# Moving per-chunk normalisation and half of the row-swap DMAs to the scalar engine, with image statistics aggregated in two stages and border sums rescheduled

A Trainium2 kernel in raw Bass, reviewed for correctness before it was run.

## The reference

~~~python
import numpy as np
import jax
import jax.numpy as jnp
def _softmax(x, axis=-1):
    return jax.nn.softmax(x, axis=axis)
def _gelu(x):
    return jax.nn.gelu(x, approximate=True)
def _silu(x):
    return jax.nn.silu(x)
def _sigmoid(x):
    return jax.nn.sigmoid(x)
def _layernorm(x, axis=-1, eps=1e-5):
    m = jnp.mean(x, axis=axis, keepdims=True)
    v = jnp.var(x, axis=axis, keepdims=True)
    return (x - m) / jnp.sqrt(v + eps)
def _scatter_add(tgt, idx, src, axis=0):
    return tgt.at[idx].add(src)
def _segment_sum(src, seg, n):
    return jax.ops.segment_sum(src, seg, n)
kernel_name = 'mk_conv_preact_d2_conv_nchw64_8ecc4f'
def setup_inputs(seed: int = 0):
    np.random.seed(seed)
    _w = jnp.asarray
    def _rec_inputs():
        import jax
        import jax.numpy as jnp
        _gk = jax.random.key(seed)
        x = -0.000125 + 0.9999 * jax.random.normal(jax.random.fold_in(_gk, 1), (8, 64, 256, 256), jnp.float32)
        return x
    x = _rec_inputs()
    def _L0_conv_setup():
        import jax, jax.numpy as jnp
        import numpy as np
        from jax import lax
        KERNEL = 3
        STRIDE = 1
        PADDING = 1
        DILATION = 1
        key = jax.random.key(seed)
        k1, k2, k3, k4, k5 = jax.random.split(key, 5)
        B, C, H, W = (8, 64, 256, 256)
        x = jax.random.normal(k1, (B, C, H, W), dtype=jnp.float32)
        depthwise_weights = jax.random.normal(k2, (C, 1, KERNEL, KERNEL), dtype=jnp.float32)
        pointwise_weights = jax.random.normal(k3, (C, C, 1, 1), dtype=jnp.float32)
        attention_weights = jax.random.normal(k4, (C, C), dtype=jnp.float32)
        global_attention_weight = jax.random.normal(k5, (C, C), dtype=jnp.float32)
        return {'x': x, 'depthwise_weights': depthwise_weights, 'pointwise_weights': pointwise_weights, 'attention_weights': attention_weights, 'global_attention_weight': global_attention_weight}
    _L0_conv_all = _L0_conv_setup()
    _L0_conv_in = {k: v for k, v in _L0_conv_all.items() if k in ('depthwise_weights', 'pointwise_weights', 'attention_weights', 'global_attention_weight', )}
    del _L0_conv_all
    def _L1_conv_setup():
        import jax, jax.numpy as jnp
        import numpy as np
        from jax import lax
        B, CIN, COUT, K, H, W = (32, 64, 64, 3, 160, 160)
        STRIDE, PAD = (1, 1)
        key = jax.random.key(seed)
        kx, kw = jax.random.split(key)
        x = jax.random.normal(kx, (B, CIN, H, W), dtype=jnp.float32)
        fan_in, fan_out = (CIN * K * K, COUT * K * K)
        std = float(np.sqrt(2.0 / (fan_in + fan_out)))
        w = jax.random.normal(kw, (COUT, CIN, K, K), dtype=jnp.float32) * std
        return {'x': x, 'w': w}
    _L1_conv_all = _L1_conv_setup()
    _L1_conv_in = {k: v for k, v in _L1_conv_all.items() if k in ('w', )}
    del _L1_conv_all
    return {
        "x": x,
        "L0_conv_depthwise_weights": _L0_conv_in["depthwise_weights"],
        "L0_conv_pointwise_weights": _L0_conv_in["pointwise_weights"],
        "L0_conv_attention_weights": _L0_conv_in["attention_weights"],
        "L0_conv_global_attention_weight": _L0_conv_in["global_attention_weight"],
        "L1_conv_w": _L1_conv_in["w"],
    }
def reference(x, L0_conv_depthwise_weights, L0_conv_pointwise_weights, L0_conv_attention_weights, L0_conv_global_attention_weight, L1_conv_w):
    import jax
    import jax.numpy as jnp
    def _L0_conv_ref(x, depthwise_weights, pointwise_weights, attention_weights, global_attention_weight):
        import jax, jax.numpy as jnp
        import numpy as np
        from jax import lax
        KERNEL = 3
        STRIDE = 1
        PADDING = 1
        DILATION = 1
        C = x.shape[1]
        dw = lax.conv_general_dilated(x, depthwise_weights, window_strides=(STRIDE, STRIDE), padding=[(PADDING, PADDING), (PADDING, PADDING)], rhs_dilation=(DILATION, DILATION), feature_group_count=C, dimension_numbers=('NCHW', 'OIHW', 'NCHW'))
        A = jax.nn.softmax(attention_weights, axis=1)
        att = jnp.einsum('cd,bdhw->bchw', A, dw)
        pw = jnp.einsum('kc,bchw->bkhw', pointwise_weights[:, :, 0, 0], att)
        G = jax.nn.softmax(global_attention_weight, axis=1)
        out = jnp.einsum('cd,bdhw->bchw', G, pw)
        return out
    def _L1_conv_ref(x, w):
        import jax, jax.numpy as jnp
        import numpy as np
        from jax import lax
        B, CIN, COUT, K, H, W = (32, 64, 64, 3, 160, 160)
        STRIDE, PAD = (1, 1)
        xb = jnp.sign(x)
        wc = jnp.clip(w, -1.0, 1.0)
        mean_val = jnp.mean(jnp.abs(wc), axis=(1, 2, 3), keepdims=True)
        bw = jnp.sign(wc) * mean_val
        out = lax.conv_general_dilated(xb, bw, window_strides=(STRIDE, STRIDE), padding=((PAD, PAD), (PAD, PAD)), dimension_numbers=('NCHW', 'OIHW', 'NCHW'))
        return out
    def _gn(v, G=32, eps=1e-5):
        B_, C_, H_, W_ = v.shape
        g = v.reshape(B_, G, C_ // G, H_, W_)
        m = jnp.mean(g, axis=(2, 3, 4), keepdims=True)
        s = jnp.var(g, axis=(2, 3, 4), keepdims=True)
        return ((g - m) / jnp.sqrt(s + eps)).reshape(v.shape)
    def _ln_c(v, eps=1e-6):
        m = jnp.mean(v, axis=1, keepdims=True)
        s = jnp.var(v, axis=1, keepdims=True)
        return (v - m) / jnp.sqrt(s + eps)
    def _ln_t(v, eps=1e-5):
        m = jnp.mean(v, axis=-1, keepdims=True)
        s = jnp.var(v, axis=-1, keepdims=True)
        return (v - m) / jnp.sqrt(s + eps)
    def _to_tokens(v):
        B_, C_, H_, W_ = v.shape
        return v.reshape(B_, C_, H_ * W_).transpose(0, 2, 1)
    def _from_tokens(t, like):
        B_, C_, H_, W_ = like.shape
        return t.transpose(0, 2, 1).reshape(B_, C_, H_, W_)
    x = x + _L0_conv_ref(_gn(x), L0_conv_depthwise_weights, L0_conv_pointwise_weights, L0_conv_attention_weights, L0_conv_global_attention_weight)
    x = x + _L1_conv_ref(_gn(x), L1_conv_w)
    return x
_drawn_inputs = setup_inputs
def setup_inputs(seed=0):
    import zlib
    import numpy as np
    out = dict(_drawn_inputs(seed))
    spreads = {}
    factors = {}
    for name, (base, spread) in spreads.items():
        noise = np.random.default_rng([zlib.crc32(name.encode()), seed]).standard_normal(out[name].shape)
        drawn = base * np.exp(spread * noise) if base else spread * noise
        out[name] = jnp.asarray(drawn.astype(out[name].dtype))
    for name, factor in factors.items():
        out[name] = (out[name] * factor).astype(out[name].dtype)
    return out
~~~

## The kernel before

This version passed the check below.

Parts that the change does not touch are left out, as marked.

~~~python
from contextlib import ExitStack
import concourse.bass as bass
import numpy as np
from concourse import mybir
F32 = mybir.dt.float32
F16 = mybir.dt.float16
I16 = mybir.dt.int16
I32 = mybir.dt.int32
ALU = mybir.AluOpType
ACT = mybir.ActivationFunctionType
AX = mybir.AxisListType
RMAX = bass.bass_isa.ReduceOp.max
ds = bass.ds
C = 64
G = 4
RING = 41
LAG = 3
BEFORE = 34
SLOTS = 13
PLACES = 16
PIECES = 16
EPS = 1e-5
PACK = 1536.0
MAGIC = 12582912.0
XSCALE = 64.0
WEXP = 2.0 ** 13
PSCALE = 2.0 ** 12
# ... lines 28 to 35 left out
def conv_preact(nc, x, att, gatt, pwT, dw, w1T, w1n, ident, same_group, members, out):
    NB, _, H, W = x.shape
    NP = H // 2
    NC = NP // G
    NH = NC // 2
    HW = W // 2
    PW = W + 2
    HPW = HW + 2
    CE = G * W
    NPIECE = NC // PIECES if NC % PIECES == 0 else 1
    NPIECES = NC // NPIECE
    assert NC == 32
    xv = x.rearrange("b c (s r) w -> b r c s w", r=2)
    ov = out.rearrange("b c (s r) w -> b r c s w", r=2)
    def place(img, i):
        return (img * NC + i) % RING * CE
    def taken(img, ch):
        at = place(img, ch.i)
        first = 0 if ch.at(0) else 1
        if ch.at(NC - 1):
            return [(at + W, 1, G - 1)]
        after = place(img, ch.i + 1)
        if after == at + CE:
            return [(at + first * W, first, G + 1 - first)]
        return [(at + first * W, first, G - first), (after, G, 1)]
    def kept(ch):
        if ch.at(0):
            return [(G * ch.z, 0, 1), (G * ch.z + 1, 1, G)]
        return [(G * ch.z + 1, 1, G - 1 if ch.at(NC - 1) else G)]
    def again(ch):
        return [(0, G, 1)] if ch.z == 2 and not ch.at(NC - 1) else []
    def packed(ch):
        if ch.at(0):
            return [(0, 0, 1), (1, 1, G)]
        if ch.q < 3:
            return [(G * ch.q + 1, 1, G)]
        return [(G * ch.q + 1, 1, G - 1)] + ([] if ch.at(NC - 1) else [(0, G, 1)])
    def shared(ch):
        return G - 1 if ch.at(NC - 1) else G
    def together(ch):
        return [(0, 0, G + 1)] if ch.at(0) else kept(ch) + again(ch)
    def swaps(ch):
        return ([(G * ch.z, 0, 1)] if ch.at(0) else []) + [(G * ch.z + 1, 1, shared(ch))] + again(ch)
    def xh_count(n):
        return 32 * sum(len(swaps(Chunk(m))) for m in range(n % 2, n + 1, 2) if m > 0)
    def buf(ch, j):
        return 2 * G - 1 if j == 0 else G * ch.par + j - 1
    ALL = NB * NC
    def parts_at(t):
        return range(NC, NC + 3) if t == 0 else range(t + BEFORE, t + BEFORE + 1)
    AGGR_STEP, SCALE_STEP = NC - 3, NC - 2
    with ExitStack() as ctx:
        def sb(name, shape, dt):
            return ctx.enter_context(nc.sbuf_tensor(name, shape, dt))
        def sem(name):
            return ctx.enter_context(nc.semaphore(name))
        psA = ctx.enter_context(nc.psum_tensor("psA", [128, 2, CE], F32))
        psB = ctx.enter_context(nc.psum_tensor("psB", [128, 2, CE // 2], F32))
        psL = ctx.enter_context(nc.psum_tensor("psL", [128, 2, CE // 2], F32))
        psP = psL[:, 1, :]
        ring = sb("ring", [128, RING * CE], F32)
        xc = sb("xc", [128, G + 1, W], F32)
        xn = sb("xn", [128, 2 * G, PW], F16)
        xh = sb("xh", [128, SLOTS, PW], F16)
        xl = sb("xl", [128, SLOTS, PW], F16)
        sg = sb("sg", [128, G + 1, PW], F16)
# ... lines 102 to 108 left out
        W1 = sb("W1", [128, 3, 3, C], F16)
        bnt = sb("bnt", [128, 2 * NC, 6], F32)
        colp = sb("colp", [128, 2, NC], F32)
        smalls = sb("smalls", [128, 90], F32)
        sums = smalls[:, 0:12].rearrange("p (a k) -> p a k", a=2)
# ... lines 114 to 116 left out
        small = smalls[0:C, 58:66].rearrange("p (a k) -> p a k", a=2)
        wst, aggr = smalls[:, 40:48], smalls[:, 48:50]
        aggr4 = smalls[:, 50:58].rearrange("p (a k) -> p a k", a=2)
        st4 = smalls[:, 58:66].rearrange("p (a k) -> p a k", a=2)
        st, columns = smalls[:, 66:78], smalls[:, 78:89]
        MG = sb("MG", [128, 128], F32)
# ... lines 123 to 134 left out
        MT = nflat[:, 3 * C:4 * C]
        U2, soft = (nflat[0:C, k * C:(k + 2) * C].rearrange("p (a c) -> p a c", a=2) for k in (4, 6))
        GG = nflat[0:C, 8 * C:10 * C]
# ... lines 138 to 148 left out
        chain = sem("vector_chain")
        stats_chain = sem("stats_chain")
        pz = sem("pool_zeroed")
        exps = sem("exps")
# ... lines 153 to 164 left out
        gg_rdy = sem("gg_ready")
        bn_done = sem("bn_done")
        xc_rdy = sem("xc_ready")
        xn_rdy = sem("xhigh_plain_ready")
        xh_rdy = sem("xhigh_ready")
        xh_in = [sem("xhigh_swapped_even"), sem("xhigh_swapped_odd")]
        right_rdy = sem("right_signs_scaled")
        xh_first = sem("xhigh_first_ready")
        xl_rdy = sem("xlow_ready")
        a_mm = sem("a_products")
        a_post = sem("a_added")
        straight_left = sem("straight_left_bank")
        cross_left = sem("crossing_left_bank")
        sign_left = sem("crossing_left_signs")
        products_done = sem("products_done")
        sums_done = sem("shared_products_done")
        sh_rdy = sem("row_sums_high_ready")
        pf_rdy = sem("shared_result_ready")
        norm_rdy = sem("normalisation_ready")
        lo_rdy = sem("low_weights_ready")
        border_rdy = sem("border_ready")
        prep_done = sem("preparation_done")
        avg_rdy = sem("avg_ready")
        mean1_rdy = sem("mean1_ready")
        sg_rdy = sem("signs_ready")
        pk_rdy = sem("packed_ready")
        b_mm = sem("b_products")
        rnd_rdy = sem("rounded_ready")
        suma_rdy = sem("suma_ready")
        y_rdy = sem("y_ready")
        aggr_rdy = sem("aggr_ready")
        gath_rdy = sem("stats_gathered")
        var_rdy = sem("var_ready")
        sqrt_rdy = sem("sqrt_ready")
        LO, HI = (0, C), (C, 128)
# ... lines 200 to 203 left out
        def _(sp):
            def load_chunk(g):
                img, i = divmod(g, NC)
                if g >= NC + 2:
                    sp.wait_ge(ld[g % 2], 32 * (ld_count(g) - 1))
                if g >= RING:
                    sp.wait_ge(stored[(g - RING) % 2], 32 * ((g - RING) // 2 + 1))
                elif g == RING - 1:
                    sp.wait_ge(prep_done, 1)
                    sp.wait_ge(w_rdy, 3)
                at = place(img, i)
                for r in range(2):
                    sp.dma_start(ring[64 * r:64 * r + 64, at:at + CE],
                                 xv[img, r, :, i * G:i * G + G, :]).then_inc(ld[g % 2], 16)
            def swap_high(n):
                ch = Chunk(n)
                sp.wait_ge(xn_rdy, n + 1)
                if n >= 2:
                    sp.wait_ge(products_done, n - 1)
                for (i0, i1), (o0, o1) in ((LO, HI), (HI, LO)):
                    for slot, j, rows in swaps(ch):
                        k = buf(ch, j)
                        sp.dma_start(xh[o0:o1, slot:slot + rows, :],
                                     xn[i0:i1, k:k + rows, :]).then_inc(xh_in[n % 2], 16)
            def store_chunk(g):
                img, i = divmod(g, NC)
                sp.wait_ge(y_rdy, g + 1)
                if g >= 2:
                    sp.wait_ge(stored[g % 2], 32 * (g // 2))
                at = place(img, i)
                for r in range(2):
                    sp.dma_start(ov[img, r, :, i * G:i * G + G, :],
                                 ring[64 * r:64 * r + 64, at:at + CE]).then_inc(stored[g % 2], 16)
            for p in range(NPIECES):
                lo, hi = p * NPIECE, (p + 1) * NPIECE
                sp.dma_start(ring[0:64, lo * CE:hi * CE], xv[0, 0, :, lo * G:hi * G, :]).then_inc(piece_in[p], 16)
            sp.wait_ge(piece_in[NPIECES - 3], 32)
            for g in range(NC, RING):
                load_chunk(g)
            for t in range(ALL):
                if t + 1 < ALL:
                    swap_high(t + 1)
                if RING <= t + RING - LAG - 3 < ALL:
                    load_chunk(t + RING - LAG - 3)
                if t > LAG:
                    store_chunk(t - LAG - 1)
            for g in range(ALL - LAG - 1, ALL):
                store_chunk(g)
            for g in (ALL - 2, ALL - 1):
                sp.wait_ge(stored[g % 2], 32 * (g // 2 + 1))
        @block.gpsimd
        def _(pool):
# ... lines 256 to 260 left out
            for edge in (0, PW - 1):
                nc.gpsimd.memset(xh[:, :, edge:edge + 1], 0.0).then_inc(pz, 1)
                nc.gpsimd.memset(xl[:, :, edge:edge + 1], 0.0).then_inc(pz, 1)
            nc.gpsimd.memset(magic[:], MAGIC).then_inc(pz, 1)
# ... lines 265 to 277 left out
            for edge in (0, PW - 1):
                nc.gpsimd.memset(sg[:, :, edge:edge + 1], 0.0).then_inc(pz, 1)
                nc.gpsimd.memset(xn[:, :, edge:edge + 1], 0.0).then_inc(pz, 1)
            def low_part(n):
                ch = Chunk(n)
                pool.wait_ge(xn_rdy, n + 1)
                for slot, j, rows in kept(ch) + again(ch):
                    k = buf(ch, j)
                    ins = nc.gpsimd.tensor_tensor(xl[:, slot:slot + rows, 1:W + 1], xc[:, j:j + rows],
                                                  xn[:, k:k + rows, 1:W + 1], ALU.subtract)
                ins.then_inc(xl_rdy, 1)
            def pack(n):
                pool.wait_ge(right_rdy, n + 1)
# ... lines 291 to 303 left out
        def _(act):
# ... lines 305 to 310 left out
            for k in range(2):
                act.wait_ge(chain, 4)
                nc.scalar.activation(expd[:, k, :], attx[:, k, :], ACT.Exp, bias=small[:, k, 1:2],
                                     accum_out=small[:, k, 2:3]).then_inc(exps, 1)
            load_pieces(6, 10)
            act.wait_ge(w1_in, 16 * 4)
            nc.scalar.activation(w1s, w1t, ACT.Sign).then_inc(w1sign, 1)
            act.wait_ge(exps, 2)
            nc.scalar.activation(early[0:C, :], small[:, 1, 2:3], ACT.Sqrt)
            act.wait_ge(w1sign, 1)
            for (p0, p1), rows in ((LO, (1, 0, 2)), (HI, (2, 1, 0))):
                for k, dy in enumerate(rows):
                    ins = nc.scalar.activation(W1[p0:p1, :, k, :], w1s[p0:p1, 3 * dy:3 * dy + 3, :], ACT.Copy)
            ins.then_inc(w_rdy, 1)
            load_pieces(10, 12)
            act.wait_ge(mt_rdy, 1)
            for (p0, p1), rows in ((LO, (2, 1, 0)), (HI, (0, 1, 2))):
                for k, dy in enumerate(rows):
                    for dx in range(3):
                        ins = nc.scalar.activation(W0f[p0:p1, dx, k, :], MT[p0:p1, :], ACT.Copy,
                                                   scale=dwt[p0:p1, 3 * dy + dx:3 * dy + dx + 1])
                if p0 == 0:
                    load_pieces(12, 14)
            ins.then_inc(w0_blocks, 1)
            act.wait_ge(w0_blocks, 1)
            nc.scalar.activation(W0t, W0f, ACT.Abs).then_inc(abs_rdy, 1)
            load_pieces(14, NPIECES)
            act.wait_ge(scale_rdy, 1)
            nc.scalar.activation(W0t, W0f, ACT.Copy, scale=wst[:, 5:6]).then_inc(w0_rdy, 1)
            nc.scalar.activation(W0h[:], W0f, ACT.Copy, scale=wst[:, 5:6]).then_inc(w0_rdy, 1)
            for p0, p1 in (LO, HI):
                ins = nc.scalar.activation(idw[p0:p1, :], idt, ACT.Copy, scale=PSCALE)
            ins.then_inc(w_rdy, 1)
            act.wait_ge(pz, 15)
            def high_part(n):
                ch = Chunk(n)
                act.wait_ge(xc_rdy, n + 1)
                if n == 0:
                    nc.scalar.activation(xh[C:128, 0:G + 1, 1:W + 1], xc[0:C], ACT.Copy).then_inc(xh_rdy, 1)
                    return
                if n >= 2:
                    act.wait_ge(products_done, n - 1)
                    act.wait_ge(xl_rdy, n - 1)
                    act.wait_ge(sh_rdy, n - 1)
                if n > 1 and ch.at(1):
                    act.wait_ge(xh_in[0], xh_count(n - 1))
                for slot, j, rows in kept(ch):
                    k = buf(ch, j)
                    ins = nc.scalar.activation(xn[:, k:k + rows, 1:W + 1], xc[:, j:j + rows], ACT.Copy)
                ins.then_inc(xn_rdy, 1)
            def signs(n):
                img, i = divmod(n, NC)
                ch = Chunk(n)
                if ch.at(0):
                    act.wait_ge(mean1_rdy, img + 1)
                act.wait_ge(a_post, n + 1 if ch.at(NC - 1) else n + 2)
                if n > 0:
                    act.wait_ge(pk_rdy, n)
                pieces = taken(img, ch)
                if ch.at(0):
                    at, _, rows = pieces[0]
                    pieces = [(at, 0, 1), (at + W, 1, rows - 1)] + pieces[1:]
                for at, j, rows in pieces:
                    ins = nc.scalar.activation(sg[:, j:j + rows, 1:W + 1], ring[:, at:at + rows * W], ACT.Sign,
                                               bias=nmean1[img % 2][:, 0:1])
                ins.then_inc(sg_rdy, 1)
                if n >= 3:
                    act.wait_ge(b_mm, n - 2)
                act.wait_ge(sg_rdy, n + 1)
                for slot, j, rows in packed(ch):
                    ins = nc.scalar.activation(pk[:, slot:slot + rows], sg[:, j:j + rows, HW:PW], ACT.Copy,
                                               scale=PACK)
                ins.then_inc(right_rdy, 1)
            def keep_shared(n):
                act.wait_ge(sums_done, n + 1)
                if n > 0:
                    act.wait_ge(a_mm, n)
                at = 2 * n % 4 * W
                nc.scalar.activation(pf[:, at:at + 2 * W], psP, ACT.Copy, scale=1.0 / PSCALE).then_inc(pf_rdy, 1)
            def round_b(n):
                act.wait_ge(b_mm, n + 1)
                if n >= 1:
                    act.wait_ge(y_rdy, n)
                nc.scalar.activation(rnd[:], psB[:, n % 2], ACT.Identity, bias=magic[:, 0:1],
                                     scale=1.0 / PACK).then_inc(rnd_rdy, 1)
            def square_root(img):
                act.wait_ge(var_rdy, img + 1)
                nc.scalar.activation(st[:, 6:7], st[:, 5:6], ACT.Sqrt).then_inc(sqrt_rdy, 1)
            square_root(0)
            high_part(0)
            for t in range(ALL):
                if t + 1 < ALL:
                    high_part(t + 1)
                if t % NC == SCALE_STEP and t // NC + 1 < NB:
                    square_root(t // NC + 1)
                if t + 1 >= LAG:
                    signs(t + 1 - LAG)
                keep_shared(t)
                if t >= LAG:
                    round_b(t - LAG)
            for g in range(ALL + 1 - LAG, ALL):
                signs(g)
            for g in range(ALL - LAG, ALL):
                round_b(g)
        @block.tensor
        def _(pe):
            pe.wait_ge(w_in, 16 * 6)
            pe.wait_ge(gt_rdy, 1)
            pe.matmul(psL[0:C, 0, 0:C], soft[:, 1, :], idt, start=True, stop=True)
            pe.matmul(psB[0:C, 0, 0:C], pwt, soft[:, 0, :], start=True, stop=True).then_inc(prep_mm, 1)
            pe.wait_ge(u_rdy, 1)
# ... lines 422 to 432 left out
            def gather_stats(img):
                if img > 0:
                    pe.wait_ge(y_rdy, (img - 1) * NC + SCALE_STEP - LAG - 1)
                pe.wait_ge(aggr_rdy, img + 1)
                pe.matmul(psL[:, 0, 0:8], grp[:], aggr4.rearrange("p a k -> p (a k)"), start=True,
                          stop=True).then_inc(gath_rdy, 1)
            def columns(ch, first, pairs, width):
                slot = G * ch.z + first
                return [(slot if slot >= 0 else SLOTS - 2, pairs, 0, pairs * width)]
            def sign_columns(ch, first):
                slot = (G * ch.q + first) % PLACES
                cut = min(G, PLACES - slot)
                out = [(slot, cut, 0, cut * HW)]
                if cut < G:
                    out.append((0, G - cut, cut * HW, G * HW))
                return out
# ... lines 449 to 554 left out
            def crossing(t, k):
# ... lines 556 to 565 left out
                elif k < 10:
                    if k == 7:
                        pe.wait_ge(xl_rdy, t + 1)
                    own_low(ch, 1, k - 7)
                elif k < 13:
# ... lines 571 to 634 left out
            for t in range(ALL):
# ... lines 636 to 639 left out
                else:
                    pe.wait_ge(xh_in[t % 2], xh_count(t))
                if t >= 2:
                    pe.wait_ge(a_post, t - 1)
                for k in range(31):
                    crossing(t, k)
                    straight(t, k)
                    if a == 1 and k == 4:
                        mean_average(img)
                    if a == SCALE_STEP and k == 4 and img + 1 < NB:
                        gather_stats(img + 1)
            pe.wait_ge(products_done, ALL)
            pe.wait_ge(pf_rdy, ALL)
            add_shared(ALL - 1, True)
            add_shared(ALL - 1, False).then_inc(a_mm, 1)
            for u in range(ALL - LAG, ALL):
                for j in range(6):
                    crossing_signs(u, j)
# ... lines 658 to 660 left out
        def _(dve):
            done = [0]
            def link(ins):
                done[0] += 1
                ins.then_inc(chain, 1)
                dve.wait_ge(chain, done[0])
            def bn_tuples(src, s):
                for g in range(CE // 512):
                    ins = nc.vector.bn_stats(bnt[:, ds(2 * s + g, 1), :].rearrange("p a s -> p (a s)"),
                                             src[:, 512 * g:512 * g + 512])
                return ins
            def edge_columns(at, rows):
                return ring[:, at:at + rows * W].rearrange("p (s w) -> p w s", s=rows)[:, 0:W:W - 1, :]
            def take_borders(img, i):
                at = place(img, i)
                ins = None
                if img > 0:
                    ins = nc.vector.reduce_sum(colp[:, :, i], edge_columns(at, G), AX.X)
                for edge, (p0, p1), lo in ((0, LO, at), (NC - 1, HI, at + CE - W)):
                    if i == edge:
                        nc.vector.reduce_sum(sums[p0:p1, img % 2, 1:2], ring[p0:p1, lo:lo + W], AX.X)
                        ins = nc.vector.tensor_copy(sums[p0:p1, img % 2, 4:6], ring[p0:p1, lo:lo + W:W - 1])
                return ins
            def stats_piece(p):
                lo, hi = p * NPIECE, (p + 1) * NPIECE
                dve.wait_ge(piece_in[p], 32)
                for i in range(lo, hi):
                    at = place(0, i)
                    ins = bn_tuples(ring[:, at:at + CE], i)
                    ins = take_borders(0, i) or ins
                return ins
            stats_piece(0)
            dve.wait_ge(att_in, 16 * 2)
            for k in range(2):
                link(nc.vector.reduce_max(small[:, k, 0:1], attx[:, k, :], AX.X))
                link(nc.vector.tensor_scalar(small[:, k, 1:2], small[:, k, 0:1], -1.0, None, ALU.mult))
            stats_piece(1)
            stats_piece(2)
            dve.wait_ge(exps, 2)
            for k in range(2):
                link(nc.vector.reciprocal(small[:, k, 3:4], small[:, k, 2:3]))
                ins = nc.vector.tensor_scalar(soft[:, k, :], expd[:, k, :], small[:, k, 3:4], None, ALU.mult)
            ins.then_inc(gt_rdy, 1)
            stats_piece(3)
# ... lines 705 to 713 left out
            dve.wait_ge(w1_in, 16 * 4)
            link(nc.vector.tensor_scalar(w1m, w1m, 1.0, -1.0, ALU.min, ALU.max))
            link(nc.vector.scalar_tensor_tensor(out=w1m, in0=w1m, scalar=-1.0, in1=w1m, op0=ALU.mult,
                                                op1=ALU.max, accum_out=wst[:, 6:7]))
# ... lines 718 to 720 left out
            taps = dwt.rearrange("p (y x) -> p x y", y=3)
            link(nc.vector.reduce_sum(parts6[:, 0, 0:3], taps, AX.X))
            for (p0, p1), y in ((LO, 2), (HI, 0)):
                nc.vector.reduce_sum(parts6[p0:p1, 0, 3:4], dwt[p0:p1, 3 * y:3 * y + 3], AX.X)
                for k, dx in ((4, 2), (5, 0)):
                    nc.vector.tensor_copy(coef[p0:p1, k:k + 1], dwt[p0:p1, 3 * y + dx:3 * y + dx + 1])
            link(nc.vector.reduce_sum(parts6[:, 0, 4:5], parts6[:, 0, 0:3], AX.X))
            nc.vector.tensor_scalar(coef[:, 0:1], parts6[:, 0, 4:5], float(H // 2 * W), None, ALU.mult)
            nc.vector.tensor_scalar(coef[:, 1:2], parts6[:, 0, 3:4], -1.0, None, ALU.mult)
            for k, dx in ((2, 2), (3, 0)):
                ins = nc.vector.tensor_scalar(coef[:, k:k + 1], parts6[:, 0, dx:dx + 1], -1.0, None, ALU.mult)
            ins.then_inc(prep_done, 1)
            stats_piece(7)
# ... lines 734 to 737 left out
            dve.wait_ge(abs_rdy, 1)
            nc.vector.reduce_max(wst[:, 0:1], w0tf, AX.X).then_inc(amax_rdy, 1)
            stats_piece(11)
            stats_piece(12)
            dve.wait_ge(amax_all, 1)
            link(nc.vector.tensor_scalar(wst[:, 2:3], wst[:, 1:2], 1e-30, None, ALU.max))
            link(nc.vector.tensor_scalar(wst[:, 3:4].bitcast(I32), wst[:, 2:3].bitcast(I32), 0x7F800000, None,
                                         ALU.bitwise_and))
            link(nc.vector.reciprocal(wst[:, 4:5], wst[:, 3:4]))
            nc.vector.tensor_scalar(wst[:, 5:6], wst[:, 4:5], WEXP, None, ALU.mult).then_inc(scale_rdy, 1)
            nc.vector.tensor_scalar(osc[:], wst[:, 3:4], 1.0 / (WEXP * XSCALE), None, ALU.mult)
            for p in range(13, NPIECES):
                ins = stats_piece(p)
            class Steps:
                def __init__(self, sem, each, img, k=0):
                    self.sem, self.count = sem, img * each + k
                def link(self, ins):
                    self.count = self.count + 1
                    ins.then_inc(self.sem, 1)
                    dve.wait_ge(self.sem, self.count)
            STATS_STEPS = 10
            def take_part(g):
                img, i = divmod(g, NC)
                dve.wait_ge(ld[g % 2], 32 * ld_count(g))
                at = place(img, i)
                bn_tuples(ring[:, at:at + CE], i)
                take_borders(img, i).then_inc(bn_done, 1)
            def stats_parts(img):
                steps = Steps(stats_chain, STATS_STEPS, img)
                if img > 0:
                    dve.wait_ge(bn_done, img * NC)
                nc.vector.memset(spare[:], 0.0)
                steps.link(nc.vector.bn_aggr(aggr, bnt[:].rearrange("p n s -> p (n s)")))
                nc.vector.tensor_scalar(aggr4[:, 0, :], member, aggr[:, 0:1], None, ALU.mult)
                nc.vector.tensor_scalar(aggr4[:, 1, :], member, aggr[:, 1:2], None,
                                        ALU.mult).then_inc(aggr_rdy, 1)
                nc.vector.tensor_copy(sums[:, img % 2, 0:1], aggr[:, 0:1])
                nc.vector.reduce_sum(sums[:, img % 2, 2:4], colp[:] if img > 0 else edge_columns(0, H // 2), AX.X)
            def stats_of_group(img):
                dve.wait_ge(gath_rdy, img + 1)
                steps = Steps(stats_chain, STATS_STEPS, img, 1)
                nc.vector.reduce_sum(st[:, 3:4], psL[:, 0, 4:8], AX.X)
                steps.link(nc.vector.reduce_sum(st[:, 2:3], psL[:, 0, 0:4], AX.X))
                steps.link(nc.vector.tensor_scalar(st4[:, 0, :], psL[:, 0, 0:4], 4.0, st[:, 2:3], ALU.mult,
                                                   ALU.subtract))
                steps.link(nc.vector.scalar_tensor_tensor(out=st4[:, 1, :], in0=st4[:, 0, :], scalar=0.25,
                                                          in1=st4[:, 0, :], op0=ALU.mult, op1=ALU.mult,
                                                          accum_out=st[:, 4:5]))
                nc.vector.tensor_scalar(st[:, 5:6], st[:, 4:5], st[:, 3:4], EPS, ALU.add,
                                        ALU.add).then_inc(var_rdy, 1)
            def scale_of_group(img):
                steps = Steps(stats_chain, STATS_STEPS, img, 4)
                dve.wait_ge(xc_rdy, img * NC)
                steps.link(nc.vector.tensor_copy(mean0[:], st[:, 2:3]))
                dve.wait_ge(sqrt_rdy, img + 1)
                steps.link(nc.vector.reciprocal(st[:, 7:8], st[:, 6:7]))
                steps.link(nc.vector.scalar_tensor_tensor(out=st[:, 9:10], in0=st[:, 5:6], scalar=st[:, 7:8],
                                                          in1=st[:, 7:8], op0=ALU.mult, op1=ALU.mult))
                steps.link(nc.vector.tensor_scalar(st[:, 10:11], st[:, 9:10], -0.5 * XSCALE, 1.5 * XSCALE, ALU.mult,
                                                   ALU.add))
                steps.link(nc.vector.tensor_tensor(rstd0[:], st[:, 10:11], st[:, 7:8], ALU.mult))
                nc.vector.scalar_tensor_tensor(out=shift0[:], in0=mean0[:], scalar=-1.0, in1=rstd0[:], op0=ALU.mult,
                                               op1=ALU.mult).then_inc(norm_rdy, 1)
                dve.wait_ge(norm_rdy, img + 1)
            def border_of_group(img):
                steps = Steps(stats_chain, STATS_STEPS, img, 9)
                steps.link(nc.vector.scalar_tensor_tensor(out=parts6[:, 0, :], in0=counts, scalar=mean0[:, 0:1],
                                                          in1=sums[:, img % 2, :], op0=ALU.mult, op1=ALU.subtract))
                nc.vector.scalar_tensor_tensor(out=parts6[:, 1, :], in0=parts6[:, 0, :], scalar=rstd0[:, 0:1],
                                               in1=coef, op0=ALU.mult, op1=ALU.mult,
                                               accum_out=border).then_inc(border_rdy, 1)
            def mean_of_x1(img):
                dve.wait_ge(avg_rdy, img + 1)
                nc.vector.tensor_scalar(nmean1[img % 2], psL[:, 0, 8:9], 4.0 / (2 * H * W * XSCALE), mean0[:, 0:1],
                                        ALU.mult, ALU.subtract).then_inc(mean1_rdy, 1)
                dve.wait_ge(mean1_rdy, img + 1)
            def normalise(img, ch):
                n = img * NC + ch.i
                for at, j, rows in taken(img, ch):
                    ins = nc.vector.tensor_scalar(xc[:, j:j + rows], ring[:, at:at + rows * W], mean0[:, 0:1],
                                                  rstd0[:, 0:1], ALU.subtract, ALU.mult)
                ins.then_inc(xc_rdy, 1)
            def sums_high(n):
                ch = Chunk(n)
                rows, lo = shared(ch), G * ch.z + 1
                if n > 0:
                    dve.wait_ge(xn_rdy, n + 1)
                    dve.wait_ge(xh_in[n % 2], xh_count(n))
                    dve.wait_ge(sums_done, n)
                k = buf(ch, 1)
                nc.vector.tensor_tensor(sh[:, 0:rows], xn[:, k:k + rows], xh[:, lo:lo + rows],
                                        ALU.add).then_inc(sh_rdy, 1)
            def add_layer0(img, ch):
                dve.wait_ge(a_mm, img * NC + ch.i + 1)
                at = place(img, ch.i)
                here = ring[:, at:at + CE]
                nc.vector.scalar_tensor_tensor(out=here, in0=psA[:, ch.par, :], scalar=osc[:, 0:1], in1=here,
                                               op0=ALU.mult, op1=ALU.add).then_inc(a_post, 1)
            def halves(img, ch):
                at = place(img, ch.i)
                here = ring[:, at:at + CE].rearrange("p (s w) -> p s w", s=G)
                return here, rnd[:].bitcast(I16)[:, :, 0:2 * HW:2], psL[:, 0, 0:G * HW].rearrange("p (s w) -> p s w", s=G)
            def add_left(img, ch):
# ... lines 841 to 845 left out
                nc.vector.scalar_tensor_tensor(out=left, in0=right, scalar=-PACK,
                                               in1=psB[:, ch.par, 0:G * HW].rearrange("p (s w) -> p s w", s=G),
                                               op0=ALU.mult, op1=ALU.add).then_inc(suma_rdy, 1)
                dve.wait_ge(suma_rdy, n + 1)
                nc.vector.scalar_tensor_tensor(out=here[:, :, 0:HW], in0=left, scalar=wmean[:, 0:1],
                                               in1=here[:, :, 0:HW], op0=ALU.mult, op1=ALU.add)
            def add_right(img, ch):
                here, right, left = halves(img, ch)
                nc.vector.scalar_tensor_tensor(out=here[:, :, HW:W], in0=right, scalar=wmean[:, 0:1],
                                               in1=here[:, :, HW:W], op0=ALU.mult,
                                               op1=ALU.add).then_inc(y_rdy, 1)
            def of(g):
                return g // NC, Chunk(g)
            link(ins)
            stats_parts(0)
            stats_of_group(0)
            scale_of_group(0)
            dve.wait_ge(w_rdy, 3)
            normalise(*of(0))
            dve.wait_ge(xc_rdy, 1)
            nc.vector.tensor_copy(xn[:, 2 * G - 1:2 * G, 1:W + 1], xc[:, 0:1])
            nc.vector.tensor_copy(xn[:, 0:G, 1:W + 1], xc[:, 1:G + 1]).then_inc(xn_rdy, 1)
            nc.vector.tensor_copy(xh[0:C, 0:G + 1, 1:W + 1], xc[C:128]).then_inc(xh_first, 1)
            border_of_group(0)
            dve.wait_ge(xh_first, 1)
            dve.wait_ge(xn_rdy, 1)
            dve.wait_ge(xh_rdy, 1)
            dve.wait_ge(xl_rdy, 1)
            normalise(*of(1))
            for t in range(ALL):
                img, a = divmod(t, NC)
                sums_high(t)
                if t > 0:
                    add_layer0(*of(t - 1))
                if a == SCALE_STEP and img + 1 < NB:
                    stats_of_group(img + 1)
                if a == 1:
                    mean_of_x1(img)
                if t > LAG:
                    add_left(*of(t - LAG - 1))
                for g in parts_at(t):
                    if g < ALL:
                        take_part(g)
                if t > LAG:
                    add_right(*of(t - LAG - 1))
                if img + 1 < NB:
                    if a == AGGR_STEP:
                        stats_parts(img + 1)
                    elif a == SCALE_STEP:
                        scale_of_group(img + 1)
                if t + 2 < ALL:
                    dve.wait_ge(xl_rdy, t + 2)
                    normalise(*of(t + 2))
                if a == SCALE_STEP and img + 1 < NB:
                    border_of_group(img + 1)
            add_layer0(*of(ALL - 1))
            for g in range(ALL - LAG - 1, ALL):
                add_left(*of(g))
                add_right(*of(g))
def kernel(x, L0_conv_depthwise_weights, L0_conv_pointwise_weights, L0_conv_attention_weights,
           L0_conv_global_attention_weight, L1_conv_w):
    import concourse.bacc as bacc
    from concourse.bass_utils import run_bass_kernel_spmd
    w1 = np.asarray(L1_conv_w)
    pair = (np.arange(128) % C) // 2
    arrays = {
        "x": x,
# ... lines 913 to 918 left out
        "ident": np.eye(C, dtype=np.float32),
        "same_group": 0.25 * (pair[:, None] == pair[None, :]).astype(np.float32),
        "members": np.eye(4, dtype=np.float32)[2 * (np.arange(128) // C) + np.arange(128) % 2],
    }
    arrays = {f"in_{k}": np.ascontiguousarray(v) for k, v in arrays.items()}
    nc = bacc.Bacc("TRN2", target_bir_lowering=False, num_devices=1)
    args = [nc.dram_tensor(k, v.shape, F32, kind="ExternalInput").ap() for k, v in arrays.items()]
    out = nc.dram_tensor("out_y", arrays["in_x"].shape, F32, kind="ExternalOutput").ap()
# ... lines 927 to 930 left out
~~~

## The change

The change takes work off the vector engine inside the chunk loop. From chunk 2 on, the scalar engine normalises as `x * rstd0 + shift0`. It also issues the HI-to-LO half of the swap DMAs from its own queue. The next image's statistics are aggregated in two stages: 26 chunks are folded into one tuple at step 23, and the rest are joined at step 29. The edge-row sums and the border terms move to steps 10 and 31, and the group scale is computed earlier in step 30 so that the scalar engine gets it sooner.

~~~diff
--- before.py
+++ after.py
@@ -82,9 +82,10 @@
         return 2 * G - 1 if j == 0 else G * ch.par + j - 1
     ALL = NB * NC
     def parts_at(t):
         return range(NC, NC + 3) if t == 0 else range(t + BEFORE, t + BEFORE + 1)
-    AGGR_STEP, SCALE_STEP = NC - 3, NC - 2
+    JOIN_STEP, AGGR_STEP, SCALE_STEP = NC - 9, NC - 3, NC - 2
+    JOINED = JOIN_STEP + BEFORE - NC + 1
     with ExitStack() as ctx:
         def sb(name, shape, dt):
             return ctx.enter_context(nc.sbuf_tensor(name, shape, dt))
         def sem(name):
@@ -182,8 +183,9 @@
         pf_rdy = sem("shared_result_ready")
         norm_rdy = sem("normalisation_ready")
         lo_rdy = sem("low_weights_ready")
         border_rdy = sem("border_ready")
+        edge_rdy = sem("edge_row_ready")
         prep_done = sem("preparation_done")
         avg_rdy = sem("avg_ready")
         mean1_rdy = sem("mean1_ready")
         sg_rdy = sem("signs_ready")
@@ -219,13 +221,12 @@
                 ch = Chunk(n)
                 sp.wait_ge(xn_rdy, n + 1)
                 if n >= 2:
                     sp.wait_ge(products_done, n - 1)
-                for (i0, i1), (o0, o1) in ((LO, HI), (HI, LO)):
-                    for slot, j, rows in swaps(ch):
-                        k = buf(ch, j)
-                        sp.dma_start(xh[o0:o1, slot:slot + rows, :],
-                                     xn[i0:i1, k:k + rows, :]).then_inc(xh_in[n % 2], 16)
+                for slot, j, rows in swaps(ch):
+                    k = buf(ch, j)
+                    sp.dma_start(xh[HI[0]:HI[1], slot:slot + rows, :],
+                                 xn[LO[0]:LO[1], k:k + rows, :]).then_inc(xh_in[n % 2], 16)
             def store_chunk(g):
                 img, i = divmod(g, NC)
                 sp.wait_ge(y_rdy, g + 1)
                 if g >= 2:
@@ -357,8 +358,13 @@
                 for slot, j, rows in kept(ch):
                     k = buf(ch, j)
                     ins = nc.scalar.activation(xn[:, k:k + rows, 1:W + 1], xc[:, j:j + rows], ACT.Copy)
                 ins.then_inc(xn_rdy, 1)
+                act.wait_ge(xn_rdy, n + 1)
+                for slot, j, rows in swaps(ch):
+                    k = buf(ch, j)
+                    nc.scalar.dma_start(xh[LO[0]:LO[1], slot:slot + rows, :],
+                                        xn[HI[0]:HI[1], k:k + rows, :]).then_inc(xh_in[n % 2], 16)
             def signs(n):
                 img, i = divmod(n, NC)
                 ch = Chunk(n)
                 if ch.at(0):
@@ -392,8 +398,17 @@
                 if n >= 1:
                     act.wait_ge(y_rdy, n)
                 nc.scalar.activation(rnd[:], psB[:, n % 2], ACT.Identity, bias=magic[:, 0:1],
                                      scale=1.0 / PACK).then_inc(rnd_rdy, 1)
+            def normalise(n):
+                img, i = divmod(n, NC)
+                if i == 0:
+                    act.wait_ge(norm_rdy, img + 1)
+                act.wait_ge(xl_rdy, n)
+                for at, j, rows in taken(img, Chunk(n)):
+                    ins = nc.scalar.activation(xc[:, j:j + rows], ring[:, at:at + rows * W], ACT.Identity,
+                                               bias=shift0[:, 0:1], scale=rstd0[:, 0:1])
+                ins.then_inc(xc_rdy, 1)
             def square_root(img):
                 act.wait_ge(var_rdy, img + 1)
                 nc.scalar.activation(st[:, 6:7], st[:, 5:6], ACT.Sqrt).then_inc(sqrt_rdy, 1)
             square_root(0)
@@ -405,8 +420,10 @@
                     square_root(t // NC + 1)
                 if t + 1 >= LAG:
                     signs(t + 1 - LAG)
                 keep_shared(t)
+                if t + 2 < ALL:
+                    normalise(t + 2)
                 if t >= LAG:
                     round_b(t - LAG)
             for g in range(ALL + 1 - LAG, ALL):
                 signs(g)
@@ -674,9 +691,12 @@
             def take_borders(img, i):
                 at = place(img, i)
                 ins = None
                 if img > 0:
-                    ins = nc.vector.reduce_sum(colp[:, :, i], edge_columns(at, G), AX.X)
+                    return nc.vector.reduce_sum(colp[:, :, i], edge_columns(at, G), AX.X)
+                return edge_row(img, i) or ins
+            def edge_row(img, i):
+                at, ins = place(img, i), None
                 for edge, (p0, p1), lo in ((0, LO, at), (NC - 1, HI, at + CE - W)):
                     if i == edge:
                         nc.vector.reduce_sum(sums[p0:p1, img % 2, 1:2], ring[p0:p1, lo:lo + W], AX.X)
                         ins = nc.vector.tensor_copy(sums[p0:p1, img % 2, 4:6], ring[p0:p1, lo:lo + W:W - 1])
@@ -754,29 +774,39 @@
                 def link(self, ins):
                     self.count = self.count + 1
                     ins.then_inc(self.sem, 1)
                     dve.wait_ge(self.sem, self.count)
-            STATS_STEPS = 10
+            STATS_STEPS = 12
             def take_part(g):
                 img, i = divmod(g, NC)
                 dve.wait_ge(ld[g % 2], 32 * ld_count(g))
                 at = place(img, i)
                 bn_tuples(ring[:, at:at + CE], i)
                 take_borders(img, i).then_inc(bn_done, 1)
+            flat = bnt[:].rearrange("p n s -> p (n s)")
+            cut = 12 * JOINED
+            first_tuples, joined, last_tuples = flat[:, 0:cut], flat[:, cut - 3:cut], flat[:, cut - 3:12 * NC]
+            def join_tuples(img):
+                steps = Steps(stats_chain, STATS_STEPS, img)
+                dve.wait_ge(bn_done, (img - 1) * NC + JOINED)
+                steps.link(nc.vector.bn_aggr(aggr, first_tuples))
+                nc.vector.memset(joined[:, 0:1], float(JOINED * CE))
+                nc.vector.tensor_copy(joined[:, 1:2], aggr[:, 0:1])
+                steps.link(nc.vector.tensor_scalar(joined[:, 2:3], aggr[:, 1:2], float(JOINED * CE), None, ALU.mult))
             def stats_parts(img):
-                steps = Steps(stats_chain, STATS_STEPS, img)
+                steps = Steps(stats_chain, STATS_STEPS, img, 2)
                 if img > 0:
                     dve.wait_ge(bn_done, img * NC)
                 nc.vector.memset(spare[:], 0.0)
-                steps.link(nc.vector.bn_aggr(aggr, bnt[:].rearrange("p n s -> p (n s)")))
+                steps.link(nc.vector.bn_aggr(aggr, last_tuples if img > 0 else flat))
                 nc.vector.tensor_scalar(aggr4[:, 0, :], member, aggr[:, 0:1], None, ALU.mult)
                 nc.vector.tensor_scalar(aggr4[:, 1, :], member, aggr[:, 1:2], None,
                                         ALU.mult).then_inc(aggr_rdy, 1)
                 nc.vector.tensor_copy(sums[:, img % 2, 0:1], aggr[:, 0:1])
                 nc.vector.reduce_sum(sums[:, img % 2, 2:4], colp[:] if img > 0 else edge_columns(0, H // 2), AX.X)
             def stats_of_group(img):
                 dve.wait_ge(gath_rdy, img + 1)
-                steps = Steps(stats_chain, STATS_STEPS, img, 1)
+                steps = Steps(stats_chain, STATS_STEPS, img, 3)
                 nc.vector.reduce_sum(st[:, 3:4], psL[:, 0, 4:8], AX.X)
                 steps.link(nc.vector.reduce_sum(st[:, 2:3], psL[:, 0, 0:4], AX.X))
                 steps.link(nc.vector.tensor_scalar(st4[:, 0, :], psL[:, 0, 0:4], 4.0, st[:, 2:3], ALU.mult,
                                                    ALU.subtract))
@@ -785,9 +815,9 @@
                                                           accum_out=st[:, 4:5]))
                 nc.vector.tensor_scalar(st[:, 5:6], st[:, 4:5], st[:, 3:4], EPS, ALU.add,
                                         ALU.add).then_inc(var_rdy, 1)
             def scale_of_group(img):
-                steps = Steps(stats_chain, STATS_STEPS, img, 4)
+                steps = Steps(stats_chain, STATS_STEPS, img, 6)
                 dve.wait_ge(xc_rdy, img * NC)
                 steps.link(nc.vector.tensor_copy(mean0[:], st[:, 2:3]))
                 dve.wait_ge(sqrt_rdy, img + 1)
                 steps.link(nc.vector.reciprocal(st[:, 7:8], st[:, 6:7]))
@@ -799,9 +829,9 @@
                 nc.vector.scalar_tensor_tensor(out=shift0[:], in0=mean0[:], scalar=-1.0, in1=rstd0[:], op0=ALU.mult,
                                                op1=ALU.mult).then_inc(norm_rdy, 1)
                 dve.wait_ge(norm_rdy, img + 1)
             def border_of_group(img):
-                steps = Steps(stats_chain, STATS_STEPS, img, 9)
+                steps = Steps(stats_chain, STATS_STEPS, img, 11)
                 steps.link(nc.vector.scalar_tensor_tensor(out=parts6[:, 0, :], in0=counts, scalar=mean0[:, 0:1],
                                                           in1=sums[:, img % 2, :], op0=ALU.mult, op1=ALU.subtract))
                 nc.vector.scalar_tensor_tensor(out=parts6[:, 1, :], in0=parts6[:, 0, :], scalar=rstd0[:, 0:1],
                                                in1=coef, op0=ALU.mult, op1=ALU.mult,
@@ -856,8 +886,11 @@
                                                op1=ALU.add).then_inc(y_rdy, 1)
             def of(g):
                 return g // NC, Chunk(g)
             link(ins)
+            spare_steps = Steps(stats_chain, STATS_STEPS, 0)
+            spare_steps.link(nc.vector.memset(spare[:], 0.0))
+            spare_steps.link(nc.vector.memset(spare[:], 0.0))
             stats_parts(0)
             stats_of_group(0)
             scale_of_group(0)
             dve.wait_ge(w_rdy, 3)
@@ -876,29 +909,33 @@
                 img, a = divmod(t, NC)
                 sums_high(t)
                 if t > 0:
                     add_layer0(*of(t - 1))
-                if a == SCALE_STEP and img + 1 < NB:
+                scaling = a == SCALE_STEP and img + 1 < NB
+                if scaling:
                     stats_of_group(img + 1)
                 if a == 1:
                     mean_of_x1(img)
                 if t > LAG:
                     add_left(*of(t - LAG - 1))
+                if scaling:
+                    scale_of_group(img + 1)
                 for g in parts_at(t):
                     if g < ALL:
                         take_part(g)
                 if t > LAG:
                     add_right(*of(t - LAG - 1))
                 if img + 1 < NB:
-                    if a == AGGR_STEP:
+                    if a == 10:
+                        edge_row(img + 1, 0)
+                    elif a == JOIN_STEP:
+                        join_tuples(img + 1)
+                    elif a == AGGR_STEP:
                         stats_parts(img + 1)
-                    elif a == SCALE_STEP:
-                        scale_of_group(img + 1)
-                if t + 2 < ALL:
-                    dve.wait_ge(xl_rdy, t + 2)
-                    normalise(*of(t + 2))
-                if a == SCALE_STEP and img + 1 < NB:
-                    border_of_group(img + 1)
+                    elif a == NC - 1:
+                        edge_row(img + 1, NC - 1).then_inc(edge_rdy, 1)
+                        dve.wait_ge(edge_rdy, img + 1)
+                        border_of_group(img + 1)
             add_layer0(*of(ALL - 1))
             for g in range(ALL - LAG - 1, ALL):
                 add_left(*of(g))
                 add_right(*of(g))
~~~

## The check

The check is the build for the chip, then a run in the instruction-level simulator with its race detector on. The run must end, and the outputs must be finite and agree with the reference within bounds. The ways it can end:

A. it passes
B. a data race: two accesses to the same memory (SBUF, PSUM or DRAM) that nothing orders, a PSUM bank conflict among them
C. a semaphore race: a wait that different increments can meet, or an increment or clear that is not ordered with a wait and can change what the wait sees
D. deadlock or hang: instructions wait on each other for ever, whether the build finds the cycle, the simulator stops, or the run times out
E. NaN or inf turns up in an output or on the way
F. wrong values: finite, but they differ from the reference by more than the check allows
G. a read of memory that was never written or still holds another tile's data, or an access out of bounds
H. the build refuses the kernel: no space, an operand or instruction that the hardware rules do not allow, or a check of the builder such as low-precision accumulation
I. the chip stops the program with an error

## The review, before the run

**xc (single buffer).** The scalar engine now writes it. `normalise(n)` does `act.wait_ge(xl_rdy, n)`, so `low_part(n-1)` on Pool has finished, and that itself followed `xn_rdy`, meaning `high_part(n-1)`. The next reader, `high_part(n)`, waits `xc_rdy >= n+1`. DVE makes increments 1 and 2. ACT makes the third only after waiting for 2, so no wait can be met by the wrong increment. Safe.

**ring reads without an `ld` wait.** `normalise` on ACT never waits on `ld`.
- For image ≥ 1, `norm_rdy` follows `take_part` of all 32 chunks on DVE, each with its own `ld` wait, and ACT waits `norm_rdy` at i == 0.
- For image 0, ACT reaches chunk 2 through `xc_rdy >= 1`, which DVE gives after every `piece_in` and after `dve.wait_ge(norm_rdy, img + 1)`.
- `add_layer0(n)` needs `a_mm`, which needs the products of chunk n, so it comes after the read.
- A reload waits for `stored`, behind `y_rdy`, behind `round_b`, which ACT issues after that read.

**rstd0 and shift0 reuse.** `scale_of_group(img)` waits `xc_rdy >= img*NC`, so the last normalisation of the old image has completed. At step t = 32·img+30 that is chunk t+1, which ACT handles in step t−1.

**Deadlock at step 30.**
- DVE needs `sqrt_rdy`. ACT gives it right after `high_part(t+1)`, which asks only for results of step t−1.
- `gather_stats` needs `y_rdy >= t-4`, given by `add_right` in DVE step t−1. Moving the scale before `add_right(t-4)` therefore closes no cycle.
- ACT `normalise(t+2)` then needs `norm_rdy` and `low_part(t+1)`, whose `xn_rdy` is already given.
- `round_b(t-3)` needs `y_rdy` from DVE step t, which does not wait for it.

**Split swaps.** Each swap still gives 2 × 16 to `xh_in[n % 2]`, as `xh_count` assumes.
- ACT waits `xn_rdy >= n+1` before its DMAs, and `products_done >= n-1` and `sh_rdy >= n-1` before that.
- Increments for n+2 cannot start on either queue until PE has waited for the full count of n.
- Reuse of `xn` two chunks later is covered the same way. Buffer 7 at i == 1 keeps its wait on `xh_in[0]`, and `low_part(n-1)` is now covered by ACT's own `xl_rdy` wait.

**stats_chain counts.** Join 2, parts 1, group 3, scale 5, border 1: twelve. The offsets 0, 2, 3, 6 and 11 agree. Image 0 replaces the join with two linked memsets.

**Two-stage statistics.** JOINED = 23+34−32+1 = 26.
- At step 23 `take_part` has reached i = 25, so `bn_done` is 32·img+26, exactly the wait.
- `first_tuples` is 312 columns. The joined triple takes 309–311. `last_tuples` is 75 columns: one triple plus 24 from six chunks.
- The count is 26·1024, and the third field is variance × count. Later `take_part` calls start at column 312.
- This rests on `bn_aggr` taking (count, mean, count·variance) triples, weighting by count and accepting 25 of them. The shown code does not prove that. It deserves the least trust.

**Edge rows and border.** Chunk 0 of the next image is loaded and still raw at step 10, and chunk 31 was taken at step 29. `edge_rdy` is incremented once per image and waited at img+1. The border is finished at step 31, before `mean_average` at step 1 of the next image. `sums` alternates by image.

**Numerics and shapes.** `shift0 = -mean0*rstd0`. One fp32 affine differs from subtract-then-multiply by no more than about the error of the fp16 high/low split. A flat ring input with a rows × W output is the form `signs` already uses. Identity with a bias operand is already used by `round_b`.

Chances: A 86%, B 4%, C 1%, D 3%, E 1%, F 3%, G 0.5%, H 1%, I 0.5%.

Forecast: A

## The result

The version passed the check. It also gave the right result on a Trainium2 chip.

## Which parts matter

Each of these was run through the same check:

- the change without its part at lines 880 to 900 (from `if a == SCALE_STEP and img + 1 < NB:`) of the kernel before: failed with a data race ("RaceCondition: Single-core race (core 0) / WRITE(xc) without proper synchronization with prior op WRITE(xc) which is DVE instruction #140, but this WRITE is only synchronized with DVE instructions through #130. / Prior Instruction I-45437 : DVE TensorScalarPtr wait:S[xlow_ready]>=2 out=[dt.float32@xc_set+256:[[1280, 128], [1, 1024]]] in=[dt.float32@ring_set+2304:[[41984, 128], [1, 1024]], dt.float32@smalls_set+81:[[90, 128], [1, 1]], dt.float32@smalls_set+82:[[90, 128], [1, 1]]] op0=AluOpType.subtract reverse0=False op1=AluOpType.mult reverse1=False appl")

## Why

**One writer of `xc` in the loop.** This is the place a run decides. The change deletes `normalise(*of(t + 2))` from the vector loop and adds `normalise(t + 2)` on the scalar engine. The version that kept the old vector loop beside the new scalar code failed with a race on `xc`. The prior write in the message waits `S[xlow_ready]>=2` and reads the ring at +2304, which is 2·1024 + 256. That is chunk 2, normalised by the vector engine at t = 0. The message does not name the second writer; in the code it is the scalar engine's chunk 2. Both sides wait for `xl_rdy` at 2, and a wait common to both does not order them.

With one writer, the order closes. `act.wait_ge(xl_rdy, n)` covers the pool's read of chunk n−1. `high_part(n - 1)` had already waited on its own `xn_rdy`. The vector engine makes `xc_rdy` increments 1 and 2, and `high_part(1)` waits for 2 before the scalar engine makes the third.

**`mean0`, `rstd0` and `shift0` at the image change.** `dve.wait_ge(xc_rdy, img * NC)` in `scale_of_group` used to wait on the vector engine itself. It now holds back the overwrite until the scalar engine has normalised the last chunk of the old image. In the other direction, `act.wait_ge(norm_rdy, img + 1)` holds chunk 0 until the new values exist. Without this second wait, nothing in the code shown orders the scalar engine's chunk 0 after the new values (not run). The first wait is backed up for `rstd0` and `shift0`: they are written after `sqrt_rdy`, and `square_root` follows `high_part(t+1)`, which waits for the same `xc_rdy` count.

**No cycle at step 30.** The vector engine waits for `sqrt_rdy` before `add_right(t-4)`. In scalar code order, `square_root` comes before `normalise(t + 2)` and `round_b(t - LAG)`. Within step t it needs only `high_part(t+1)` and `var_rdy`, which `stats_of_group` has given. The tensor engine's `gather_stats` needs `y_rdy` at t−4, which `add_right(t-5)` gave in vector step t−1. Placing `square_root` after `normalise(t + 2)` would make the scalar engine wait for `norm_rdy`, while the vector engine waits for `sqrt_rdy` before it can give it (not run).

**Swaps on two queues.** Each piece still adds 32, now 16 from each queue, so `xh_count` keeps its factor 32. Chunk n+2 cannot add early: `high_part(n+2)` waits `products_done` and `sh_rdy` at n+1, and both follow waits for chunk n's full count. The sync queue's copy waits on `xn_rdy`, so it comes later still. The added `act.wait_ge(xn_rdy, n + 1)` orders the scalar engine's DMA after its own writes. Without it the DMA could read rows still being written, because a sequencer waits only for dispatch (the Trainium skill, "PSUM — Partial Sum Buffer"; not run here).

**Two-stage statistics.** At step 23 the count of taken parts is 3 + 32·img + 23 = 32·img + 26, the value `join_tuples` waits for. The joined triple occupies columns 309 to 311, and later chunks write from 312. The links per image are 2 + 1 + 3 + 5 + 1 = 12, matching `STATS_STEPS` and the offsets 2, 3, 6 and 11. Image 0 fills the first two with linked memsets. Dropping those would leave `stats_parts(0)` waiting for 3 with only 1 made (not run).

**Not settled.** The passing runs show that `bn_aggr` takes the joined triple within the check's bounds. No run isolates that part, the moved edge rows or the split swaps. The tensor engine's waits are partly in lines left out.

## On a chip

A simulator pass by itself is no proof for a chip. The Trainium skill's page "DMA: Bandwidth & Descriptors" says that only the full count shows that all data landed, and the code waits for full counts. This version also gave the right result on a Trainium2 chip.

## The review in hindsight

The forecast was right. The step that decided it was the `xc` paragraph: "`normalise(n)` does `act.wait_ge(xl_rdy, n)`", together with the count that the vector engine makes increments 1 and 2 and the scalar engine the third only after waiting for 2. The run with the vector loop left as it was shows that the change depends on this, since a second writer under the same `xl_rdy` wait raced.

The step-30 tracing was also sound. It placed `square_root` ahead of the scalar engine's wait for `norm_rdy` and found the `y_rdy` value already given in the previous vector step.

The review named the `bn_aggr` triple format as the least trusted place, because the printed code does not prove it. The pass on the simulator and on the chip shows that the use is good within the bounds.

## What to carry to other kernels

When a stage moves from one engine to another, remove the old writer in the same change, or order it with the new one. Two writers on different engines that wait for the same semaphore value are not ordered with each other by that wait, as the race on `xc` showed. Then recheck every wait that used to concern a single engine, and every count that is now fed from two queues.
